# A change to a kernel

A Trainium2 kernel in raw Bass. Each change is traced through the code before it is run; then its result is given, and at the end why.

## The inputs

From the reference program:

~~~python
kernel_name = 'mk_xattn_seq_d1_seqx_r2_e184a8'
~~~

The reference program's inputs, by name, type and shape:

~~~text
x: float32 [2, 2048, 640]
ctx_2048: float32 [2, 154, 1024]
L0_xattn_Wq: float32 [640, 640]
L0_xattn_Wk: float32 [640, 1024]
L0_xattn_Wv: float32 [640, 1024]
L0_xattn_Wk_ip: float32 [640, 1024]
L0_xattn_Wv_ip: float32 [640, 1024]
L0_xattn_Wo: float32 [640, 640]
L0_xattn_bo: float32 [640]
~~~

## The kernel

This version passes the check below. Lines that stand in the diff are not repeated here, as marked.

~~~python
from contextlib import ExitStack
import numpy as np
import concourse.bass as bass
from concourse import mybir
ACT = mybir.ActivationFunctionType
ALU = mybir.AluOpType
AXIS = mybir.AxisListType
F32 = mybir.dt.float32
F32R = mybir.dt.float32r
P = 128
BATCHES, SEQ, C, CTX_C = 2, 2048, 640, 1024
HEADS, KEYS, BRANCHES = 20, 77, 2
D = C // HEADS
SCALE = float(np.float32(1.0) / np.sqrt(np.float32(D)))
GROUP = P // D
# ... lines 16 to 35 stand in the diff
class Unit:
    def __init__(self, t, c):
        carry, c = divmod(c, GROUPS * BATCHES)
        self.t, self.c = t + carry, c
        self.batch, self.g = divmod(c, GROUPS)
        self.slot = c % 2
        self.fixed = isinstance(self.t, int)
    def plus(self, k):
        return Unit(self.t, self.c + k)
    def tile_plus(self, k):
        return Unit(self.t, self.c - self.g + k * GROUPS)
    def number(self, scale=1, plus=0):
        return self.t * (GROUPS * BATCHES * scale) + (self.c * scale + plus)
    def tile(self, scale=1, plus=0):
        return self.t * (BATCHES * scale) + (self.batch * scale + plus)
    def uses_of_slot(self, scale=1):
        return self.t * (GROUPS * BATCHES // 2 * scale) + (self.c // 2 + 1) * scale
    def exists(self):
        return not self.fixed or 0 <= self.t < STEPS
def wait(eng, sem, value):
    if not isinstance(value, int) or value > 0:
        eng.wait_ge(sem, value)
def build(nc, x_d, ctx_d, wq_d, wk_d, wv_d, wo_d, bo_d, out_d):
    with ExitStack() as stack:
        def sbuf(name, shape, dt=F32, scope=stack):
            return scope.enter_context(nc.sbuf_tensor(name, shape, dt))
        def psum(name):
            return stack.enter_context(nc.psum_tensor(name, [P, 512], F32))
        def sem(name):
            return stack.enter_context(nc.semaphore(name))
        wq_hi = sbuf("wq_hi", [P, GROUPS, C], F32R)
        wo_hi = sbuf("wo_hi", [P, GROUPS, C], F32R)
        with ExitStack() as raw:
            wq_raw = sbuf("wq_raw", [P, GROUPS, C], scope=raw)
            wo_raw = sbuf("wo_raw", [P, GROUPS, C], scope=raw)
# ... lines 71 to 93 stand in the diff
        attn_hi = sbuf("attn_hi", [P, BATCHES, GROUPS, N], F32R)
        attn_lo = sbuf("attn_lo", [P, BATCHES, GROUPS, N], F32R)
        res = sbuf("res", [P, GROUPS, N])
        y = sbuf("y", [P, 2, N])
        q_ps = psum("q_ps")
        x_ps = psum("x_ps")
# ... lines 100 to 107 stand in the diff
        ctx_loaded = [[sem(f"ctx_loaded{br}_{n}") for n in range(len(PIECES))] for br in range(BRANCHES)]
        wk_loaded = [[sem(f"wk_loaded{br}_{n}") for n in range(len(PIECES))] for br in range(BRANCHES)]
        wv_loaded = [[sem(f"wv_loaded{br}_{n}") for n in range(len(PIECES))] for br in range(BRANCHES)]
# ... lines 111 to 135 stand in the diff
        y_added = sem("y_added")
        last_added = sem("last_added")
        attn_hi_done, attn_lo_done = sem("attn_hi_done"), sem("attn_lo_done")
        res_loaded = [sem(f"res_loaded{m}") for m in range(GROUPS)]
# ... lines 140 to 162 stand in the diff
        @block.sync
        def _(sp):
            def pieces(weights, br, loaded, parts=range(len(PIECES)), with_ctx=False):
                w = stage[br][:].rearrange("p (k c) -> p k c", k=CTX_CHUNKS)
                for n in parts:
                    first, end = PIECES[n]
                    if with_ctx:
                        sp.dma_start(ctx[:, br, first:end], ctx_d[:, br, first:end]).then_inc(ctx_loaded[br][n], DMA)
                    sp.dma_start(w[:, first:end], weights[br, :, first:end]).then_inc(loaded[br][n], DMA)
            pieces(wk_d, 0, wk_loaded, with_ctx=True)
            pieces(wk_d, 1, wk_loaded, with_ctx=True)
            sp.wait_ge(k_acc, 1)
            pieces(wv_d, 0, wv_loaded, range(3))
            sp.dma_start(wq_raw[:], wq_d).then_inc(wq_loaded, DMA)
            pieces(wv_d, 0, wv_loaded, range(3, 4))
            sp.dma_start(x_raw[:], x_d[0, 0]).then_inc(x_loaded, DMA)
            pieces(wv_d, 0, wv_loaded, range(4, len(PIECES)))
            sp.dma_start(bo[:], bo_d).then_inc(bo_loaded, DMA)
            sp.wait_ge(k_acc, 2)
            pieces(wv_d, 1, wv_loaded)
            sp.wait_ge(x_lo_done, 1)
            sp.dma_start(x_raw[:], x_d[0, 1]).then_inc(x_loaded, DMA)
            sp.dma_start(wo_raw[:], wo_d).then_inc(wo_loaded, DMA)
            def store(c):
                wait(sp, y_added, c.number(1, 1))
                sp.dma_start(out_d[c.t, c.batch, :, c.g, :], res[:, c.g, :]).then_inc(stored, DMA)
            def load_residual(c):
                wait(sp, stored, c.number(DMA, (1 - GROUPS) * DMA))
                if c.fixed and c.number() == 0:
                    sp.wait_ge(v_acc, BRANCHES)
                sp.dma_start(res[:, c.g, :], x_d[c.t, c.batch, :, c.g, :]).then_inc(res_loaded[c.g], DMA)
            def emit(u):
                ahead, old, new = u.tile_plus(2), u.plus(-OUT_LAG - 2), u.plus(GROUPS - OUT_LAG - 3)
                if new.exists() and not (new.fixed and new.number() >= LAST.number()):
                    load_residual(new)
                if old.exists():
                    store(old)
                if u.g == 2 and ahead.exists():
                    wait(sp, x_lo_done, u.tile(1, 2))
                    sp.dma_start(x_raw[:], x_d[ahead.t, ahead.batch]).then_inc(x_loaded, DMA)
            emit.engine = sp
            stages(emit)
            for m in (-3, -2):
                store(LAST.plus(m))
            for n, c in enumerate(LAST_CHUNKS):
                sp.wait_ge(last_added, n + 1)
                sp.dma_start(out_d[c.t, c.batch, :, c.g, :], last_place(c)).then_inc(stored, DMA)
            sp.wait_ge(stored, TILES * GROUPS * DMA)
        @block.gpsimd
        def _(pool):
            nc.gpsimd.memset(ident[:], 0.0).then_inc(consts, 1)
# ... lines 214 to 246 stand in the diff
                nc.gpsimd.tensor_tensor(res[:, c.g, :], y[:, c.slot, :], res[:, c.g, :], ALU.add).then_inc(y_added, 1)
# ... lines 248 to 282 stand in the diff
                nc.scalar.activation(x_hi[:, u.batch], x_raw[:], ACT.Copy).then_inc(x_hi_done, 1)
            def add_bias(c):
                wait(act, out_ready, c.number(1, 1))
# ... lines 286 to 307 stand in the diff
                    split_x(ahead)
            def weight_high(hi, raw, loaded, done):
                act.wait_ge(loaded, DMA)
                nc.scalar.activation(hi, raw, ACT.Copy).then_inc(done, 1)
            def keep_keys(item):
                br, g = divmod(item, GROUPS)
                act.wait_ge(k_acc, br + 1)
                nc.scalar.activation(keys[:, g, :, br, :],
                                     k_banks[br][g % 2][:, group_cols(g)].rearrange("p (b n) -> p b n", b=BATCHES),
# ... lines 317 to 397 stand in the diff
                if c.number() < LAST.number():
                    dve.wait_ge(res_loaded[c.g], c.tile(DMA, DMA))
# ... lines 400 to 440 stand in the diff
        @block.tensor
        def _(pe):
            LAST_CHUNK = PASSES * (GROUPS - 1)
            def product_step(n, out, hi, lo, moving_hi, moving_lo):
                kind, k = divmod(n, GROUPS - 1) if n < LAST_CHUNK else (n - LAST_CHUNK, GROUPS - 1)
                return nc.tensor.matmul(out, (lo if kind == 1 else hi)(k), (moving_lo if kind == 2 else moving_hi)(k),
                                        start=(n == 0), stop=(n == STEPS_OF_PRODUCT - 1), skip_group_check=True)
            def project_q(u, first=0, end=STEPS_OF_PRODUCT):
                if not u.exists():
                    return
                cols = slice(u.g * P, (u.g + 1) * P)
                if first == 0:
                    if u.g == 0:
                        wait(pe, x_lo_done, u.tile(1, 1))
                    wait(pe, q_done, u.number())
                for n in range(first, end):
                    done = product_step(n, q_ps[:, 0:N], lambda k: wq_hi[:, k, cols], lambda k: wq_lo[:, k, cols],
                                        lambda k: x_hi[:, u.batch, k, :], lambda k: x_lo[:, u.batch, k, :])
                if end == STEPS_OF_PRODUCT:
# ... lines 460 to 495 stand in the diff
                out_chunk(c, x_ps, first, end)
            def out_chunk(c, bank, first=0, end=STEPS_OF_PRODUCT):
                cols = slice(c.g * P, (c.g + 1) * P)
                for n in range(first, end):
                    if c.g == 0 and n == 0:
                        wait(pe, attn_hi_done, c.number(1, GROUPS - 1))
                    if c.g == 0 and n == 2 * (GROUPS - 1):
                        wait(pe, attn_lo_done, c.number(1, GROUPS - 1))
                    if c.g == 0 and n == LAST_CHUNK:
                        wait(pe, attn_hi_done, c.number(1, GROUPS))
                    if c.g == 0 and n == STEPS_OF_PRODUCT - 1:
                        wait(pe, attn_lo_done, c.number(1, GROUPS))
                    done = product_step(n, bank[:, 0:N], lambda k: wo_hi[:, k, cols], lambda k: wo_lo[:, k, cols],
                                        lambda k: attn_hi[:, c.batch, k, :], lambda k: attn_lo[:, c.batch, k, :])
                if end == STEPS_OF_PRODUCT:
                    done.then_inc(out_ready, 1)
            def end_last_tiles():
                final = LAST.plus(GROUPS - 1)
                chunks = [(bank[:, 0:N], slice(m * P, (m + 1) * P)) for m, bank in enumerate(last_out[1:])]
                def grow(k, some=chunks):
                    pe.wait_ge(attn_hi_done, LAST.number(1, k + 1))
                    for out, cols in some:
                        for w in (wo_hi, wo_lo):
                            nc.tensor.matmul(out, w[:, k, cols], attn_hi[:, LAST.batch, k, :],
                                             start=(k == 0 and w is wo_hi), stop=False, skip_group_check=True)
                    pe.wait_ge(attn_lo_done, LAST.number(1, k + 1))
                    for out, cols in some:
                        done = nc.tensor.matmul(out, wo_hi[:, k, cols], attn_lo[:, LAST.batch, k, :], start=False,
                                                stop=(k == GROUPS - 1), skip_group_check=True)
                    if k == GROUPS - 1:
                        done.then_inc(out_ready, 1)
# ... lines 527 to 558 stand in the diff
                w = stage[br][:].rearrange("p (k c) -> p k c", k=CTX_CHUNKS)
                for k in chunks:
                    for n, (first, _) in enumerate(PIECES):
                        if k == first:
                            pe.wait_ge(ctx_loaded[br][n], DMA)
                            pe.wait_ge(weights_loaded[br][n], DMA)
                    for g in range(GROUPS):
                        done = nc.tensor.matmul(banks[g % 2][:, group_cols(g)], w[:, k, g * P:(g + 1) * P],
                                                ctx[:, br, k].rearrange("p b n -> p (b n)"), start=(k == 0 and g < 2),
# ... lines 568 to 584 stand in the diff
                nc.tensor.matmul(x_ps[:, 0:P], ident[:], ident[:], start=True, stop=True)
            for br in range(BRANCHES):
                project_ctx(k_banks[br], wk_loaded, br, range(CTX_CHUNKS), k_acc)
            project_ctx(v_banks, wv_loaded, 0, range(CTX_CHUNKS), v_acc)
            pe.wait_ge(k_done, K_ITEMS)
            first = Unit(0, 0)
            def project_ip_values(first_chunk, end):
                project_ctx(v_banks, wv_loaded, 1, range(first_chunk, end), v_acc)
            for n in range(2):
                pe.wait_ge(v_kept[n], 1)
            project_ip_values(0, 2)
            pe.wait_ge(wq_lo_done, 1)
            project_q(first)
            project_ip_values(2, 3)
            scores(first)
            project_ip_values(3, 5)
# ... lines 601 to 616 stand in the diff
    from concourse.bass_utils import run_bass_kernel_spmd
    def chunked(w):
        w = np.asarray(w)
        return np.ascontiguousarray(w.T.reshape(w.shape[1] // P, P, w.shape[0]).transpose(1, 0, 2))
    x = np.asarray(x)
    ctx = np.asarray(ctx_2048)
    arrays = {
        "x_in": np.ascontiguousarray(x.reshape(BATCHES, STEPS, N, GROUPS, P).transpose(1, 0, 4, 3, 2)),
        "ctx_in": np.ascontiguousarray(ctx.reshape(BATCHES, BRANCHES, KEYS, CTX_CHUNKS, P).transpose(4, 1, 3, 0, 2)),
        "wq_in": chunked(L0_xattn_Wq),
        "wk_in": np.stack([chunked(L0_xattn_Wk), chunked(L0_xattn_Wk_ip)]),
        "wv_in": np.stack([chunked(L0_xattn_Wv), chunked(L0_xattn_Wv_ip)]),
        "wo_in": chunked(L0_xattn_Wo),
        "bo_in": np.ascontiguousarray(np.asarray(L0_xattn_bo).reshape(GROUPS, P).T),
    }
    nc = bacc.Bacc("TRN2", target_bir_lowering=False, num_devices=1)
    args = [nc.dram_tensor(name, a.shape, mybir.dt.from_np(a.dtype), kind="ExternalInput").ap()
            for name, a in arrays.items()]
    out = nc.dram_tensor("y_out", (STEPS, BATCHES, P, GROUPS, N), F32, kind="ExternalOutput").ap()
    build(nc, *args, out)
    y = run_bass_kernel_spmd(nc, [arrays], core_ids=[0]).results[0]["y_out"]
    return np.ascontiguousarray(y.transpose(1, 0, 4, 3, 2)).reshape(BATCHES, SEQ, C)
~~~

## The check

Each version is built for the chip and then run in the instruction-level simulator with its race detector on. The run must end, and the outputs must be finite and agree with the reference within bounds. A version can fail by a data race, a semaphore race, a deadlock, NaN or inf, wrong values, a read of memory that it has not written, or a refusal by the build. The simulator fills memory that was never written with NaN and refuses most reads of bytes that still belong to an earlier tile.

## Change 1, to the kernel above

~~~diff
--- before.py
+++ after.py
@@ -16,20 +16,20 @@
 GROUPS = C // P
 CTX_CHUNKS = CTX_C // P
 N = 256
-SUB = N // P
 TILES = BATCHES * SEQ // N
 STEPS = TILES // BATCHES
 UNITS = TILES * GROUPS
-BLK = BRANCHES * KEYS
-REST = D
-MAIN = BLK - REST
-VALUES = 2 * BATCHES
+WIDTH = D
+WIDTHS = KEYS // WIDTH + 1
+PADDED = WIDTHS * WIDTH
+HALVES = 2
+ROWS = P // HALVES
+SPANS = N // ROWS
 PASSES = 3
 STEPS_OF_PRODUCT = PASSES * GROUPS
 OUT_LAG = 6
 Q_AHEAD = 2
 PAIR = 2
-HALF = D // 2
 WARM_UP = 7
 PIECES = [(0, 1), (1, 2), (2, 4), (4, 6), (6, 8)]
 DMA = 16
@@ -71,23 +71,19 @@
         wq_lo = sbuf("wq_lo", [P, GROUPS, C], F32R)
         wo_lo = sbuf("wo_lo", [P, GROUPS, C], F32R)
         keys = sbuf("keys", [P, GROUPS, BATCHES, BRANCHES, KEYS])
-        v = sbuf("v", [P, GROUPS, VALUES, P])
-        v_chan = sbuf("v_chan", [P, GROUPS, BATCHES, BRANCHES, KEYS])
-        v_rest = sbuf("v_rest", [P, GROUPS, BATCHES, GROUP, REST])
+        v = sbuf("v", [P, GROUPS, BATCHES, WIDTHS, P])
+        v_chan = sbuf("v_chan", [P, GROUPS, BATCHES, WIDTHS, HALVES, BRANCHES, WIDTH])
         bo = sbuf("bo", [P, GROUPS])
         ident = sbuf("ident", [P, P])
-        head_rows = sbuf("head_rows", [P, GROUP])
         x_raw = sbuf("x_raw", [P, GROUPS, N])
         x_hi = sbuf("x_hi", [P, BATCHES, GROUPS, N], F32R)
         x_lo = sbuf("x_lo", [P, BATCHES, GROUPS, N], F32R)
         q = sbuf("q", [P, 2, N])
-        row_max = sbuf("row_max", [P, GROUP, SUB * BRANCHES])
-        row_sum = sbuf("row_sum", [P, GROUP, SUB * BRANCHES])
-        row_inv = sbuf("row_inv", [P, 2, GROUP * SUB, BRANCHES])
-        probs = sbuf("probs", [P, 2, GROUP, SUB, BLK])
-        rest = sbuf("rest", [P, SUB, GROUP, REST])
-        p_main = sbuf("p_main", [P, GROUP, N])
-        p_rest = sbuf("p_rest", [P, N])
+        row_neg = sbuf("row_neg", [P, GROUP, SPANS])
+        row_sum = sbuf("row_sum", [P, GROUP, SPANS])
+        row_inv = sbuf("row_inv", [P, 2, GROUP, SPANS])
+        probs = sbuf("probs", [P, 2, GROUP, SPANS, PADDED])
+        turned = sbuf("turned", [P, 2, GROUP, SPANS, PADDED])
         with ExitStack() as before:
             stage = [sbuf(f"stage{i}", [P, CTX_CHUNKS * C], scope=before) for i in range(BRANCHES)]
             ctx = sbuf("ctx", [P, BRANCHES, CTX_CHUNKS, BATCHES, KEYS], scope=before)
@@ -100,8 +96,7 @@
         s_ps = stack.enter_context(nc.psum_tensor("s_ps", [P, GROUP, 512], F32))
         b_ps = [s_ps[:, 0, :], s_ps[:, 1, :]]
         a_ps = [s_ps[:, 2, :], s_ps[:, 3, :]]
-        pv_ps = psum("pv_ps")
-        main_ps = psum("main_ps")
+        pv_ps = stack.enter_context(nc.psum_tensor("pv_ps", [P, HALVES, 512], F32))
         x_loaded = sem("x_loaded")
         wq_loaded, wo_loaded = sem("wq_loaded"), sem("wo_loaded")
         bo_loaded = sem("bo_loaded")
@@ -111,25 +106,23 @@
         wq_hi_done, wq_lo_done = sem("wq_hi_done"), sem("wq_lo_done")
         wo_hi_done, wo_lo_done = sem("wo_hi_done"), sem("wo_lo_done")
         consts = sem("consts")
-        head_rows_done = sem("head_rows_done")
+        padded = sem("padded")
         k_acc = sem("k_acc")
         k_done = sem("k_done")
         v_acc = sem("v_acc")
         v_kept = [sem(f"v_kept{n}") for n in range(2)]
-        v_rest_done = sem("v_rest_done")
         v_turned = sem("v_turned")
-        v_done = sem("v_done")
-        p_zeroed = sem("p_zeroed")
+        v_placed = [sem(f"v_placed{n}") for n in range(2)]
         x_hi_done, x_lo_done = sem("x_hi_done"), sem("x_lo_done")
         q_acc = sem("q_acc")
         q_done = sem("q_done")
-        s_ready, s_drained = sem("s_ready"), sem("s_drained")
+        s_ready = sem("s_ready")
         max_done = sem("max_done")
-        exp_done = sem("exp_done")
+        direct_done = sem("direct_done")
+        sub_done, exp_done = sem("sub_done"), sem("exp_done")
         sum_done, inv_done = sem("sum_done"), sem("inv_done")
-        p_done, rest_done = sem("p_done"), sem("rest_done")
-        main_turned, rest_turned = sem("main_turned"), sem("rest_turned")
-        main_kept, rest_kept = sem("main_kept"), sem("rest_kept")
+        p_done = sem("p_done")
+        p_turned = sem("p_turned")
         pv_ready = sem("pv_ready")
         out_ready = sem("out_ready")
         y_done = sem("y_done")
@@ -140,23 +133,42 @@
         stored = sem("stored")
         K_ITEMS = BRANCHES * GROUPS
         k_banks = [a_ps, b_ps]
-        v_banks = [pv_ps, main_ps]
-        turn_banks = [x_ps, pv_ps, main_ps]
+        v_banks = [pv_ps[:, 0, :], pv_ps[:, 1, :]]
+        turn_banks = [x_ps, *v_banks]
+        V_ITEMS = GROUPS * BATCHES
         def rows_of(j):
             return slice(j * D, (j + 1) * D)
         def group_cols(g):
             return slice(g // 2 * BATCHES * KEYS, (g // 2 + 1) * BATCHES * KEYS)
+        def heads_of(half):
+            return slice(half * PAIR, (half + 1) * PAIR)
+        def by_span(weighted):
+            return weighted.rearrange("p h (s c) -> p h s c", c=WIDTH)
+        def in_halves(attn):
+            return attn.rearrange("p (s h c) -> p h s c", h=HALVES, c=WIDTH)
+        def copy_values(copy, n, br):
+            groups = GROUPS // 2 + 1 - n
+            held = v_banks[n][:, 0:groups * BATCHES * KEYS].rearrange("p (g b n) -> p g b n", g=groups, b=BATCHES)
+            for w in range(WIDTHS):
+                size = min(WIDTH, KEYS - w * WIDTH)
+                for h in range(HALVES):
+                    done = copy(v_chan[:, n::2, :, w, h, br, 0:size], held[:, :, :, w * WIDTH:w * WIDTH + size])
+            done.then_inc(v_kept[n], 1)
         LAST = Unit(STEPS - 1, GROUPS)
         last_out = [x_ps, s_ps[:, 0, :], s_ps[:, 1, :], s_ps[:, 2, :], s_ps[:, 3, :], q_ps]
         LAST_CHUNKS = [LAST.plus(m) for m in range(-1, GROUPS)]
         def last_place(c):
             return x_raw[:, c.g, :] if c.number() >= LAST.number() else res[:, c.g, :]
         block = stack.enter_context(nc.Block())
-        def stages(emit, first=0):
+        def stages(emit, first=0, unrolled=False):
             def pair(t, first=0):
                 for c in range(first, GROUPS * BATCHES):
                     emit(Unit(t, c))
             pair(0, first)
+            if unrolled:
+                for t in range(1, STEPS):
+                    pair(t)
+                return
             with emit.engine.Fori(1, STEPS - 1) as t:
                 pair(t)
             pair(STEPS - 1)
@@ -214,33 +226,17 @@
             pool.wait_ge(consts, 1)
             nc.gpsimd.affine_select(out=ident[:], in_=ident[:], compare_op=ALU.not_equal, fill=1.0, base=0,
                                     pattern=[[-1, P]], channel_multiplier=1).then_inc(consts, 1)
+            nc.gpsimd.memset(v_chan[:], 0.0).then_inc(padded, 1)
+            nc.gpsimd.memset(probs[:], 0.0).then_inc(padded, 1)
             def split_x(u):
                 wait(pool, x_hi_done, u.tile(1, 1))
                 nc.gpsimd.tensor_tensor(x_lo[:, u.batch], x_raw[:], x_hi[:, u.batch].bitcast(F32),
                                         ALU.subtract).then_inc(x_lo_done, 1)
-            def normalise(u):
-                wait(pool, inv_done, u.number(1, 1))
-                rows = probs[:, u.slot].rearrange("p j s n -> p (j s) n")
-                for br, keys in enumerate((slice(0, KEYS), slice(KEYS, MAIN))):
-                    size = keys.stop - keys.start
-                    nc.gpsimd.tensor_tensor(rows[:, :, keys], rows[:, :, keys], row_inv[:, u.slot, :, br].unsqueeze(2)
-                                            .broadcast_to([P, GROUP * SUB, size]), ALU.mult).then_inc(p_done, 1)
-            def normalise_rest(u):
-                shape = [P, SUB, GROUP, REST]
-                wait(pool, rest_turned, u.number())
-                nc.gpsimd.tensor_tensor(rest[:], probs[:, u.slot, :, :, MAIN:].rearrange("p j s n -> p s j n"),
-                                        row_inv[:, u.slot, :, 1].rearrange("p (j s) -> p s j", s=SUB).unsqueeze(3)
-                                        .broadcast_to(shape), ALU.mult).then_inc(rest_done, 1)
-            def rest_of_values(g):
-                if g == 0:
-                    for n in range(2):
-                        pool.wait_ge(v_kept[n], BRANCHES)
-                    pool.wait_ge(head_rows_done, 1)
-                shape = [P, BATCHES, GROUP, REST]
-                nc.gpsimd.tensor_tensor(v_rest[:, g], v_chan[:, g].rearrange("p b r n -> p b (r n)")[:, :, MAIN:]
-                                        .unsqueeze(2).broadcast_to(shape),
-                                        head_rows[:].unsqueeze(1).unsqueeze(3).broadcast_to(shape), ALU.mult
-                                        ).then_inc(v_rest_done, 1)
+            def normalise(u, half):
+                wait(pool, inv_done, u.number(2, half + 1))
+                rows = probs[:, u.slot, heads_of(half), :, 0:KEYS]
+                inv = row_inv[:, u.slot, heads_of(half)].unsqueeze(3).broadcast_to([P, PAIR, SPANS, KEYS])
+                nc.gpsimd.tensor_tensor(rows, rows, inv, ALU.mult).then_inc(p_done, 1)
             def add_residual(c):
                 wait(pool, y_done, c.number(1, 1))
                 wait(pool, res_loaded[c.g], c.tile(DMA, DMA))
@@ -248,35 +244,36 @@
             def emit(u):
                 ahead, last, chunk = u.tile_plus(1), u.plus(-1), u.plus(-OUT_LAG - 1)
                 if last.exists():
-                    normalise(last)
-                    normalise_rest(last)
+                    for half in range(2):
+                        normalise(last, half)
                 if chunk.exists():
                     add_residual(chunk)
                 if u.g == 1 and ahead.exists() and not (u.fixed and u.number() == 1):
                     split_x(ahead)
             split_x(Unit(0, 0))
             split_x(Unit(0, GROUPS))
-            for g in range(GROUPS):
-                rest_of_values(g)
             emit.engine = pool
             stages(emit)
-            normalise(LAST.plus(GROUPS - 1))
-            normalise_rest(LAST.plus(GROUPS - 1))
+            for half in range(2):
+                normalise(LAST.plus(GROUPS - 1), half)
             add_residual(LAST.plus(-2))
         @block.scalar
         def _(act):
             def keep_q(u):
                 wait(act, q_acc, u.number(1, 1))
                 nc.scalar.activation(q[:, u.slot, :], q_ps[:, 0:N], ACT.Copy).then_inc(q_done, 1)
-            def exp(u, half):
-                heads = slice(half * PAIR, (half + 1) * PAIR)
-                wait(act, s_drained, u.number(2, half + 1))
-                nc.scalar.activation(probs[:, u.slot, heads], probs[:, u.slot, heads], ACT.Exp).then_inc(exp_done, 1)
-            def keep_main(u, s):
-                wait(act, main_turned, u.number(SUB, s + 1))
-                nc.scalar.activation(p_main[0:MAIN, :, s * P:(s + 1) * P],
-                                     main_ps[0:MAIN].rearrange("p (j n) -> p j n", j=GROUP), ACT.Copy
-                                     ).then_inc(main_kept, 1)
+            def exp_direct(u):
+                wait(act, max_done, u.number(2, 1))
+                for j in range(PAIR):
+                    for i in range(SPANS):
+                        done = nc.scalar.activation(probs[:, u.slot, j, i, 0:KEYS], s_ps[:, j, i * KEYS:(i + 1) * KEYS],
+                                                    ACT.Exp, bias=row_neg[:, j, i:i + 1],
+                                                    accum_out=row_sum[:, j, i:i + 1])
+                done.then_inc(direct_done, 1)
+            def exp(u):
+                wait(act, sub_done, u.number(1, 1))
+                rows = probs[:, u.slot, heads_of(1), :, 0:KEYS]
+                nc.scalar.activation(rows, rows, ACT.Exp).then_inc(exp_done, 1)
             def split_x(u):
                 wait(act, x_loaded, u.tile(DMA, DMA))
                 wait(act, q_acc, u.number(1, -GROUPS))
@@ -286,22 +283,16 @@
                 nc.scalar.activation(y[:, c.slot, :], x_ps[:, 0:N], ACT.Identity, bias=bo[:, c.g:c.g + 1]).then_inc(y_done, 1)
             def attn_high(u):
                 wait(act, pv_ready, u.number(1, 1))
-                nc.scalar.activation(attn_hi[:, u.batch, u.g, :], pv_ps[:, 0:N], ACT.Copy).then_inc(attn_hi_done, 1)
+                nc.scalar.activation(in_halves(attn_hi[:, u.batch, u.g, :]), by_span(pv_ps[:, :, 0:P]), ACT.Copy).then_inc(attn_hi_done, 1)
             def emit(u):
-                ahead, nxt, last = u.tile_plus(2), u.plus(Q_AHEAD), u.plus(-1)
+                ahead, nxt = u.tile_plus(2), u.plus(Q_AHEAD)
                 chunk = u.plus(-OUT_LAG)
                 if u.plus(-2).exists():
                     attn_high(u.plus(-2))
-                exp(u, 0)
-                if chunk.exists():
-                    exp(u, 1)
-                    keep_main(last, 0)
-                else:
-                    keep_main(last, 0)
-                    exp(u, 1)
+                exp_direct(u)
+                exp(u)
                 if nxt.exists():
                     keep_q(nxt)
-                keep_main(last, 1)
                 if chunk.exists():
                     add_bias(chunk)
                 if u.g == GROUPS - 1 and ahead.exists():
@@ -317,81 +308,76 @@
                                      ACT.Copy, scale=SCALE).then_inc(k_done, 1)
             def keep_v(br):
                 act.wait_ge(v_acc, br + 1)
-                nc.scalar.activation(v_chan[:, 0::2, :, br, :],
-                                     v_banks[0][:, 0:3 * BATCHES * KEYS].rearrange("p (g b n) -> p g b n", g=3, b=BATCHES),
-                                     ACT.Copy).then_inc(v_kept[0], 1)
-            def place_v(g):
-                act.wait_ge(v_turned, g + 1)
-                nc.scalar.activation(v[:, g], turn_banks[g % 3][:].rearrange("p (i c) -> p i c", i=VALUES),
-                                     ACT.Copy).then_inc(v_done, 1)
+                copy_values(lambda out, held: nc.scalar.activation(out, held, ACT.Copy), 0, br)
+            def place_v(i):
+                act.wait_ge(v_turned, i + 1)
+                g, b = divmod(i, BATCHES)
+                nc.scalar.activation(v[:, g, b].rearrange("p w c -> p (w c)"), turn_banks[i % 3][:, 0:WIDTHS * P],
+                                     ACT.Copy).then_inc(v_placed[0], 1)
             act.wait_ge(consts, 2)
             for item in range(K_ITEMS):
                 keep_keys(item)
             weight_high(wq_hi[:], wq_raw[:], wq_loaded, wq_hi_done)
             split_x(Unit(0, 0))
+            act.wait_ge(padded, 2)
             keep_v(0)
             keep_q(Unit(0, 0))
-            for half in range(2):
-                exp(Unit(0, 0), half)
+            exp_direct(Unit(0, 0))
+            exp(Unit(0, 0))
             keep_q(Unit(0, 1))
             split_x(Unit(0, GROUPS))
             for k in range(3):
                 weight_high(wo_hi[:, k], wo_raw[:, k], wo_loaded, wo_hi_done)
             keep_v(1)
-            for g in range(GROUPS):
-                place_v(g)
-            for half in range(2):
-                exp(Unit(0, 1), half)
+            exp_direct(Unit(0, 1))
+            exp(Unit(0, 1))
             keep_q(Unit(0, 2))
-            act.wait_ge(p_zeroed, 1)
-            keep_main(Unit(0, 0), 0)
+            for i in range(0, V_ITEMS, 2):
+                place_v(i)
             for k in range(3, GROUPS):
                 weight_high(wo_hi[:, k], wo_raw[:, k], wo_loaded, wo_hi_done)
             keep_q(Unit(0, 3))
-            keep_main(Unit(0, 0), 1)
             act.wait_ge(bo_loaded, DMA)
             emit.engine = act
             stages(emit, 2)
             attn_high(LAST.plus(GROUPS - 2))
-            for s in range(SUB):
-                keep_main(LAST.plus(GROUPS - 1), s)
             attn_high(LAST.plus(GROUPS - 1))
         @block.vector
         def _(dve):
-            nc.vector.memset(p_main[96:P], 0.0).then_inc(p_zeroed, 1)
-            dve.wait_ge(consts, 2)
-            nc.vector.tensor_reduce(head_rows[:], ident[:].rearrange("p (j d) -> p j d", j=GROUP), AXIS.X, ALU.add
-                                    ).then_inc(head_rows_done, 1)
             def weight_low(hi, raw, lo, hi_done, count, done):
                 dve.wait_ge(hi_done, count)
                 nc.vector.tensor_tensor(lo, raw, hi.bitcast(F32), ALU.subtract).then_inc(done, 1)
-            def by_row(scores):
-                return scores.rearrange("p j (q n) -> p j q n", n=KEYS)
-            def find_max(u):
-                wait(dve, s_ready, u.number(1, 1))
-                nc.vector.tensor_reduce(row_max[:], by_row(s_ps[:, :, 0:SUB * BLK]), AXIS.X, ALU.max
+            def scores_of(half):
+                return s_ps[:, heads_of(half), 0:SPANS * KEYS].rearrange("p j (i n) -> p j i n", n=KEYS)
+            def find_max(u, half):
+                if half == 0:
+                    wait(dve, s_ready, u.number(1, 1))
+                nc.vector.tensor_reduce(row_neg[:, heads_of(half)], scores_of(half), AXIS.X, ALU.max, negate=True
                                         ).then_inc(max_done, 1)
-            def take_max(u, half):
+            def take_max(u):
+                wait(dve, max_done, u.number(2, 2))
+                nc.vector.tensor_tensor(probs[:, u.slot, heads_of(1), :, 0:KEYS], scores_of(1),
+                                        row_neg[:, heads_of(1)].unsqueeze(3).broadcast_to([P, PAIR, SPANS, KEYS]),
+                                        ALU.add).then_inc(sub_done, 1)
+            def turn(u, half):
+                wait(dve, p_done, u.number(2, half + 1))
+                nc.vector.transpose(turned[:, u.slot, heads_of(half)].rearrange("p j i n -> p (j i n)"),
+                                    probs[:, u.slot, heads_of(half)].rearrange("p j i n -> p (j i n)")
+                                    ).then_inc(p_turned, 1)
+            def invert(u, half):
                 if half == 0:
-                    wait(dve, max_done, u.number(1, 1))
-                heads = slice(half * PAIR, (half + 1) * PAIR)
-                nc.vector.tensor_tensor(by_row(probs[:, u.slot, heads].rearrange("p j s n -> p j (s n)")),
-                                        by_row(s_ps[:, heads, 0:SUB * BLK]),
-                                        row_max[:, heads].unsqueeze(3).broadcast_to([P, PAIR, SUB * BRANCHES, KEYS]),
-                                        ALU.subtract).then_inc(s_drained, 1)
-            def invert(u):
-                wait(dve, exp_done, u.number(2, 2))
-                nc.vector.tensor_reduce(row_sum[:], by_row(probs[:, u.slot].rearrange("p j s n -> p j (s n)")),
-                                        AXIS.X, ALU.add).then_inc(sum_done, 1)
-                wait(dve, sum_done, u.number(1, 1))
-                nc.vector.reciprocal(row_inv[:, u.slot].rearrange("p (j s) r -> p j (s r)", j=GROUP), row_sum[:]).then_inc(inv_done, 1)
+                    wait(dve, direct_done, u.number(1, 1))
+                else:
+                    wait(dve, exp_done, u.number(1, 1))
+                    nc.vector.tensor_reduce(row_sum[:, heads_of(1)], probs[:, u.slot, heads_of(1), :, 0:KEYS],
+                                            AXIS.X, ALU.add).then_inc(sum_done, 1)
+                    wait(dve, sum_done, u.number(1, 1))
+                nc.vector.reciprocal(row_inv[:, u.slot, heads_of(half)], row_sum[:, heads_of(half)]).then_inc(inv_done, 1)
             def attn_low(u):
                 wait(dve, attn_hi_done, u.number(1, 1))
-                nc.vector.tensor_tensor(attn_lo[:, u.batch, u.g, :], pv_ps[:, 0:N],
-                                        attn_hi[:, u.batch, u.g, :].bitcast(F32), ALU.subtract).then_inc(attn_lo_done, 1)
-            def keep_rest(u):
-                wait(dve, rest_turned, u.number(1, 1))
-                nc.vector.tensor_copy(p_rest[:], pv_ps[:, N:2 * N]).then_inc(rest_kept, 1)
+                nc.vector.tensor_tensor(in_halves(attn_lo[:, u.batch, u.g, :]), by_span(pv_ps[:, :, 0:P]),
+                                        in_halves(attn_hi[:, u.batch, u.g, :].bitcast(F32)), ALU.subtract
+                                        ).then_inc(attn_lo_done, 1)
             def finish_last(n):
                 c = LAST_CHUNKS[n]
                 dve.wait_ge(out_ready, c.number(1, 1))
@@ -400,41 +386,44 @@
                 nc.vector.scalar_tensor_tensor(out=last_place(c), in0=last_out[n][:, 0:N], scalar=bo[:, c.g:c.g + 1],
                                                in1=last_place(c), op0=ALU.add, op1=ALU.add).then_inc(last_added, 1)
             def emit(u):
-                find_max(u)
-                for half in range(2):
-                    take_max(u, half)
                 if u.plus(-2).exists():
                     attn_low(u.plus(-2))
-                invert(u)
-                keep_rest(u.plus(-1))
+                for half in range(2):
+                    find_max(u, half)
+                take_max(u)
+                if u.plus(-1).exists():
+                    for half in range(2):
+                        turn(u.plus(-1), half)
+                for half in range(2):
+                    invert(u, half)
             def low_weights(first, end):
                 for k in range(first, end):
                     weight_low(wo_hi[:, k], wo_raw[:, k], wo_lo[:, k], wo_hi_done, k + 1, wo_lo_done)
             def keep_v(br):
                 dve.wait_ge(v_acc, br + 1)
-                nc.vector.tensor_copy(v_chan[:, 1::2, :, br, :],
-                                      v_banks[1][:, 0:2 * BATCHES * KEYS].rearrange("p (g b n) -> p g b n", g=2, b=BATCHES)
-                                      ).then_inc(v_kept[1], 1)
+                copy_values(nc.vector.tensor_copy, 1, br)
+            def place_v(i):
+                dve.wait_ge(v_turned, i + 1)
+                g, b = divmod(i, BATCHES)
+                nc.vector.tensor_copy(v[:, g, b].rearrange("p w c -> p (w c)"), turn_banks[i % 3][:, 0:WIDTHS * P]
+                                      ).then_inc(v_placed[1], 1)
             weight_low(wq_hi[:], wq_raw[:], wq_lo[:], wq_hi_done, 1, wq_lo_done)
+            dve.wait_ge(padded, 2)
             keep_v(0)
-            find_max(Unit(0, 0))
-            for half in range(2):
-                take_max(Unit(0, 0), half)
-            invert(Unit(0, 0))
+            emit(Unit(0, 0))
             low_weights(0, 3)
             keep_v(1)
-            find_max(Unit(0, 1))
-            for half in range(2):
-                take_max(Unit(0, 1), half)
-            invert(Unit(0, 1))
+            emit(Unit(0, 1))
+            for i in range(1, V_ITEMS, 2):
+                place_v(i)
             low_weights(3, GROUPS)
-            keep_rest(Unit(0, 0))
             dve.wait_ge(bo_loaded, DMA)
             emit.engine = dve
             stages(emit, 2)
             finish_last(0)
             attn_low(LAST.plus(GROUPS - 2))
-            keep_rest(LAST.plus(GROUPS - 1))
+            for half in range(2):
+                turn(LAST.plus(GROUPS - 1), half)
             attn_low(LAST.plus(GROUPS - 1))
             for n in range(1, len(LAST_CHUNKS)):
                 finish_last(n)
@@ -460,36 +449,30 @@
                     done.then_inc(q_acc, 1)
             def scores(u):
                 wait(pe, q_done, u.number(1, 1))
-                wait(pe, s_drained, u.number(2))
-                for s in range(SUB):
+                wait(pe, direct_done, u.number())
+                wait(pe, sub_done, u.number())
+                for i in range(SPANS):
                     for j in range(GROUP):
-                        done = nc.tensor.matmul(s_ps[:, j, s * BLK:(s + 1) * BLK],
-                                                q[rows_of(j), u.slot, s * P:(s + 1) * P],
-                                                keys[rows_of(j), u.g, u.batch].rearrange("p r n -> p (r n)"),
-                                                start=True, stop=True, skip_group_check=True)
+                        for a in range(GROUP):
+                            h, br = divmod(a, BRANCHES)
+                            first = i * ROWS + h * WIDTH
+                            done = nc.tensor.matmul(s_ps[rows_of(a), j, i * KEYS:(i + 1) * KEYS],
+                                                    q[rows_of(j), u.slot, first:first + WIDTH],
+                                                    keys[rows_of(j), u.g, u.batch, br, :],
+                                                    start=True, stop=True, skip_group_check=True)
                 done.then_inc(s_ready, 1)
-            def turn_main(u, s):
-                if s == 0:
-                    wait(pe, p_done, u.number(BRANCHES, BRANCHES))
-                wait(pe, main_kept, u.number(SUB, s))
-                for j in range(GROUP):
-                    done = nc.tensor.transpose(main_ps[0:MAIN, j * P:(j + 1) * P], probs[:, u.slot, j, s, 0:MAIN], ident[:])
-                done.then_inc(main_turned, 1)
-            def turn_rest(u):
-                wait(pe, rest_done, u.number(1, 1))
+            def weigh_values(u):
+                wait(pe, p_turned, u.number(2, 2))
                 wait(pe, attn_lo_done, u.number())
-                for s in range(SUB):
-                    done = nc.tensor.transpose(pv_ps[:, N + s * P:N + (s + 1) * P],
-                                               rest[:, s].rearrange("p j i -> p (j i)"), ident[:])
-                done.then_inc(rest_turned, 1)
-            def weigh_values(u):
-                wait(pe, main_kept, u.number(SUB, SUB))
-                wait(pe, rest_kept, u.number(1, 1))
-                for j in range(GROUP):
-                    nc.tensor.matmul(pv_ps[rows_of(j), 0:N], v[:, u.g, u.batch, rows_of(j)], p_main[:, j, :],
-                                     start=True, stop=False, skip_group_check=True)
-                nc.tensor.matmul(pv_ps[:, 0:N], v[:, u.g, BATCHES + u.batch, :], p_rest[:], start=False, stop=True,
-                                 skip_group_check=True).then_inc(pv_ready, 1)
+                for w in range(WIDTHS):
+                    for h in range(HALVES):
+                        rows = slice(h * ROWS, (h + 1) * ROWS)
+                        for j in range(GROUP):
+                            done = nc.tensor.matmul(by_span(pv_ps[rows_of(j), :, 0:P])[:, h],
+                                                    v[rows, u.g, u.batch, w, rows_of(j)],
+                                                    turned[rows, u.slot, j, :, w * WIDTH:(w + 1) * WIDTH],
+                                                    start=(w == 0), stop=(w == WIDTHS - 1), skip_group_check=True)
+                done.then_inc(pv_ready, 1)
             def project_out(c, first=0, end=STEPS_OF_PRODUCT):
                 if first == 0:
                     wait(pe, y_done, c.number())
@@ -527,32 +510,22 @@
                 pe.wait_ge(y_done, LAST.number(1, -1))
                 out_chunk(LAST_CHUNKS[0], x_ps)
                 weigh_values(final.plus(-1))
-                turn_main(final, 0)
-                pe.wait_ge(s_drained, 2 * UNITS)
-                grow(0)
-                turn_main(final, 1)
-                turn_rest(final)
-                grow(1)
+                pe.wait_ge(direct_done, UNITS)
+                pe.wait_ge(sub_done, UNITS)
+                for k in range(GROUPS - 1):
+                    grow(k)
                 weigh_values(final)
                 for chunk in chunks:
-                    for k in range(2, GROUPS):
-                        grow(k, [chunk])
+                    grow(GROUPS - 1, [chunk])
             def emit(u):
-                last, chunk = u.plus(-1), u.plus(-OUT_LAG)
-                scores(u)
+                chunk = u.plus(-OUT_LAG)
                 if u.plus(-2).exists():
                     weigh_values(u.plus(-2))
+                scores(u)
                 if u.plus(Q_AHEAD).exists():
                     project_q(u.plus(Q_AHEAD))
-                    turn_main(last, 0)
-                    if chunk.exists():
-                        project_out(chunk)
-                else:
-                    project_out(chunk, 0, 8)
-                    turn_main(last, 0)
-                    project_out(chunk, 8)
-                turn_main(last, 1)
-                turn_rest(last)
+                if chunk.exists():
+                    project_out(chunk)
                 if u.fixed and u.number() == OUT_LAG - 1:
                     pe.wait_ge(wo_lo_done, GROUPS)
             def project_ctx(banks, weights_loaded, br, chunks, done_sem):
@@ -568,17 +541,16 @@
                                                 stop=(k == CTX_CHUNKS - 1), skip_group_check=True)
                     if k == CTX_CHUNKS - 1:
                         done.then_inc(done_sem, 1)
-            def turn_v(g):
-                pe.wait_ge(v_rest_done, g + 1)
-                if g >= 3:
-                    pe.wait_ge(v_done, g - 2)
-                bank = turn_banks[g % 3]
-                for b in range(BATCHES):
-                    nc.tensor.transpose(bank[:, b * P:(b + 1) * P],
-                                        v_chan[:, g, b].rearrange("p r n -> p (r n)")[:, 0:P], ident[:])
-                for b in range(BATCHES):
-                    done = nc.tensor.transpose(bank[:, (BATCHES + b) * P:(BATCHES + b + 1) * P],
-                                               v_rest[:, g, b].rearrange("p j i -> p (j i)"), ident[:])
+            def turn_v(i):
+                g, b = divmod(i, BATCHES)
+                if i == 0:
+                    for n in range(2):
+                        pe.wait_ge(v_kept[n], BRANCHES)
+                if i >= 3:
+                    pe.wait_ge(v_placed[(i - 3) % 2], (i - 3) // 2 + 1)
+                for w in range(WIDTHS):
+                    done = nc.tensor.transpose(turn_banks[i % 3][:, w * P:(w + 1) * P],
+                                               v_chan[:, g, b, w].rearrange("p h r k -> p (h r k)"), ident[:])
                 done.then_inc(v_turned, 1)
             pe.wait_ge(consts, 2)
             for _ in range(WARM_UP):
@@ -601,16 +573,14 @@
             project_q(first.plus(1))
             project_ip_values(5, CTX_CHUNKS)
             scores(first.plus(1))
-            for g in range(GROUPS):
-                turn_v(g)
             project_q(first.plus(2))
-            pe.wait_ge(v_done, GROUPS)
-            turn_main(first, 0)
+            for i in range(V_ITEMS):
+                turn_v(i)
             project_q(first.plus(3))
-            turn_main(first, 1)
-            turn_rest(first)
+            for n in range(2):
+                pe.wait_ge(v_placed[n], V_ITEMS // 2)
             emit.engine = pe
-            stages(emit, 2)
+            stages(emit, 2, unrolled=True)
             end_last_tiles()
 def kernel(x, ctx_2048, L0_xattn_Wq, L0_xattn_Wk, L0_xattn_Wv, L0_xattn_Wk_ip, L0_xattn_Wv_ip, L0_xattn_Wo, L0_xattn_bo):
     import concourse.bacc as bacc
~~~

### Trace

1. The diff, in order.
- Constants: WIDTH 32, WIDTHS 77//32+1 = 3, PADDED 96, HALVES 2, ROWS 64, SPANS 4.
- SBUF: `v`, `v_chan` and `probs` reshaped; `turned` and `row_neg` new; `rest`, `p_main`, `p_rest`, `v_rest`, `head_rows` gone.
- PSUM: `pv_ps` takes two banks, replacing `pv_ps` and `main_ps`.
- Semaphores: `padded`, `v_placed`, `direct_done`, `sub_done`, `p_turned` new.
- Helpers `by_span`, `in_halves`, `copy_values`; `stages` gets `unrolled`.
- Pool: two memsets, `normalise` per half. ACT: `exp_direct`, `exp`, even `place_v`. DVE: negated maxima, `turn`, `invert` per half, odd `place_v`. PE: 32x32 score tiles, new `weigh_values`, `turn_v` over 10 items, a new tail.

2. Space. `wq_lo` and `wo_lo` follow the closed `raw` scope: weights 4 x 12800 = 51200. keys 6160; v 15360; v_chan 15360; row tensors 256; probs 12288; turned 12288; bo, ident, x_raw, x_hi, x_lo, q about 28180; stages and ctx 50816. The sum is about 191.9 KB against about 208 KiB usable. PSUM: 4 + 2 + q_ps + x_ps = 8 banks. Both fit.

3. Values layout. `copy_values` with n=0 gives 3 groups, n=1 gives 2; sizes are 32, 32, 13, so keys 0..76 are all copied. `v_chan[:, g, b, w]` flattens (h r k) to 128 columns; transposed, row h*64+br*32+k holds key w*32+k of branch br. Are the 19 pad keys defined? `memset(v_chan[:], 0.0)` and `memset(probs[:], 0.0)` each raise `padded`; ACT and DVE both wait for 2 before their first copy. PE transposes only after `v_kept[n]` reaches 2, hence after the memsets.

4. Scores layout. For a = (h, br), output rows a*32.. use q columns i*64+h*32.., so a partition is (h, br, token) and the free position is (j, i, key), ending at 308 of 512. `transpose` on [128, 768] turns 32x32 blocks where they stand, which the Trainium skill describes as a grid of independently transposed blocks. `turned[a*32+k, j, i, w*32+token]` then matches v's row h*64+br*32+k. Contraction over 64 rows sums both branches, each already divided by its own sum. Output bank h, column s*32+c, is token s*64+h*32+c, exactly `"p (s h c) -> p h s c"`. The values agree.

5. PE tile rules. Does a bank get writes from two row tiles? In `scores`, row tile j writes only bank j; in `weigh_values`, row half h writes only bank h. The Trainium skill's PSUM page limits two open groups per bank x quadrant: at w=0 each (h, j) starts once in its own bank x quadrant, and w=1,2 add to the same columns. No clearing crosses groups. Start partitions are 0/32/64/96 and 0/64.

6. Drain of `s_ps`. `scores(u)` waits `direct_done >= u` and `sub_done >= u`. Removing `s_drained` could expose `find_max`: half 0 precedes `exp_direct` through max_done 2u+1, and half 1 precedes `take_max` through 2u+2. ACT reads banks 0,1 while DVE reads banks 2,3, so they do not collide. DVE's half 0 read of banks 0,1 has completed by the ACT wait.

7. Row tensors. `row_neg` is rewritten only after s_ready u+2, hence after direct_done and sub_done u+1. `row_sum[:, 0:2]` from `accum_out` at u+1 is gated by max_done of u+1, raised after `invert(u)` on the FIFO DVE. The half 1 reduce writes heads 2,3 and the reciprocal waits `sum_done`. For the eight activations only the last increments; ScalarE is strict FIFO. `bias=-max` gives exp(s-max) for half 0; half 1 adds the same negated value before `exp`.

8. Slots. probs slot at u+2: ACT waits max_done of u+2, which DVE issues after `turn(u)` in emit(u+1). `row_inv` slot at u+2: `invert(u+2)` follows `turn(u+1)`, which waits p_done 2(u+1)+1 and +2, so `normalise(u)` has ended. turned slot: `turn(u+2)` in emit(u+3) follows `attn_low(u+1)`, whose chain runs through pv_ready u+2, after weigh(u). pv_ps: weigh(u) waits attn_lo_done u, and the low part follows the high part.

9. Turn banks. Item i uses bank i%3 and waits `v_placed[(i-3)%2] >= (i-3)//2+1`: i=3 wants ACT count 1, i=4 DVE count 1, i=9 ACT count 4 (item 6, the fourth even one). Before emit(2), PE waits 5 and 5. Each semaphore has one incrementing engine. Items 0..2 follow both v_kept counts.

10. Startup trips. PE scores(0) -> DVE emit(0) max, sub -> ACT exp -> DVE invert(0). ACT keep_q(1), then split_x(5) lets Pool reach emit(1): normalise(0) needs inv_done 1,2, present. PE scores(1) needs direct_done 1, sub_done 1. DVE emit(1): turn(0) needs p_done 2. Could invert(1) stall it? ACT's exp(1) needs only sub_done 2, raised before turn(0). PE issues project_q(2) before turn_v, so ACT keep_q(2) passes and place_v starts. project_q(3) needs q_done 3. No cycle.

11. Middle trip u=6: weigh(4) needs p_turned 10, from DVE emit(5), and attn_lo_done 4. scores(6) needs q_done 7. project_out(0) needs attn hi/lo counts up to 5; ACT and DVE emit(6) begin with unit 4. attn_hi for unit 10 is written after weigh(10) in PE emit(12), past project_out(4) in emit(10). Ordered.

12. Unrolling. STEPS is 8, `range(1, STEPS)` covers t=1..7, so PE sees units 2..79 with integer waits equal to the loop values of the others.

13. Tail. PE: out_chunk(74); weigh(78) needs p_turned 158 (DVE emit(79)) and attn_lo_done 78. `direct_done` and `sub_done` reach 80. grow(3) needs attn hi and lo 79: DVE passes finish_last(0) on out_ready 75, then attn_low(78). turn(79) needs p_done 160 from Pool; weigh(79) needs 160 turns. grow(4) needs 80, 80, supplied after weigh(79). Each final chunk increments out_ready for 76..80.

14. Operands. The new elementwise operands have at most three free dimensions; Pool touches SBUF only; PSUM writes are fp32 from PE; `tensor_tensor` has one PSUM input. Acceptance of `negate=True` and of a wide fp32 DVE transpose is not shown by any printed line, and nothing speaks against either.

15. Weighing. No fault was reached. The riskiest new access is ACT's `exp_direct` overwriting probs and row_sum while DVE may still read them; `wait(act, max_done, u.number(2, 1))`, with turn and invert earlier on the DVE queue, closes it. The forecast is a pass, with leftover doubt on builder details.

Verdict before the run: it passes the check (chance of passing: 83 in 100).

### Result

The version failed with a data race.

~~~text
RaceCondition: Single-core race (core 0)
WRITE(y) without proper synchronization with prior op READ(y) which is Pool instruction #27, but this WRITE is only synchronized with Pool instructions through #26.
Prior Instruction I-379 :  PL TensorTensor wait:S[res_loaded0]>=16 out=[dt.float32@res_set:[[1280, 128], [1, 256]]] in=[dt.float32@y_set:[[512, 128], [1, 256]], dt.float32@res_set:[[1280, 128], [1, 256]]] op=AluOpType.add  update:S[y_added]++1
Current Instruction I-852 : ACT Activation wait:S[out_ready]>=3 out=[dt.float32@y_set:[[512, 128], [1, 256]]] in=[dt.float32@x_ps_set:[[512, 128], [1, 256]], dt.float32@bo_set+2:[[5, 128], [1, 1]], 1, 0] func=ActivationFunctionType.Identity  update:S[y_done]++1
~~~

## Trying a fix

In the message Pool's add at `res_loaded0` >= 16 reads `y` as instruction #27; it is `add_residual` of chunk 0. ACT's write at `out_ready` >= 3 is `add_bias` of chunk 2, same slot, ordered only through #26. ACT reaches it in `emit(8)`. Its `max_done` 17 follows DVE's `turn(6)`, which waits `p_done` 14, raised by `normalise(6, 1)`. Pool issues `add_residual` of chunk 0 just after that, in `emit(7)`. Previously `keep_main(last, 1)` waited for turned probabilities of unit 7, normalised in Pool's `emit(8)`, after that add. Change 1 removed `keep_main` and supplied no other order. Before writing chunk c, ACT needs the adds through c-2: `y_added` >= c-1. A wait at the write serves startup, loop and last trips without reordering Pool's work.

~~~diff
--- before.py
+++ after.py
@@ -280,4 +280,5 @@
                 nc.scalar.activation(x_hi[:, u.batch], x_raw[:], ACT.Copy).then_inc(x_hi_done, 1)
             def add_bias(c):
+                wait(act, y_added, c.number(1, -1))
                 wait(act, out_ready, c.number(1, 1))
                 nc.scalar.activation(y[:, c.slot, :], x_ps[:, 0:N], ACT.Identity, bias=bo[:, c.g:c.g + 1]).then_inc(y_done, 1)
~~~

Chunks 0 and 1 skip the wait; chunk 2 waits for 1, and chunk 73 for 72. Pool supplies c-1 in the emit before ACT's, from older `y_done`, `inv_done` and residual loads, so no cycle appears. Later `y_added` increments follow the counted ones on Pool's queue, so no semaphore race is expected. Recounting `probs`, `turned`, `row_inv` and `attn_hi` reuse found no sibling. A fault first reached in the loop or tail is the leftover risk. Chance of passing: 86 in 100.

The patched version passed the check.

The run confirms that the added wait orders the reuse of `y` and that no second fault hid behind it in the simulator; the patched version was not run on a chip. It cures the fault with the order needed: ACT gives up running ahead of Pool's add of chunk c-2. Moving `add_residual(chunk)` before the two `normalise` calls in Pool's `emit` is another place to mend, not run.

## Why change 1 failed

`y` has two slots, so the write of chunk c may start only when chunk c-2 has been read. Before the change the order came indirectly, and on two paths. For chunk 2, PE issued `turn_main(last, 0)`, which waits for unit 7's `p_done`, before it ended `project_out(chunk)`, so `out_ready` carried the order; `keep_main(last, 1)` carried it too. After the change `out_ready` for chunk 2 reaches only as far as unit 6's `p_done`, through `weigh_values(u.plus(-2))`, and that does not cover the add of chunk 0. The rule comes from the Trainium skill's overview: engines run independently, and unsynced concurrent access to the same memory is a real hazard. On a chip a late Pool could read chunk c's data.

The trace in hindsight. No step visited `y`. Step 1 did not list that `keep_main` left ACT's `emit`, and the waits on `main_turned` were never followed to what else they ordered. Step 8 covered only the `probs`, `row_inv`, `turned` and `pv_ps` reuse. Step 11 traced chunk order through the attn buffers and ended "Ordered." without the two-slot `y` buffer. The unprinted assumption was that unchanged `add_bias` and `add_residual` stayed ordered.

Setting Pool's `emit(7)` (`normalise(last, half)` twice, then `add_residual(chunk)`) beside ACT's `emit(8)` would have shown it: neither `exp_direct(u)`, nor `attn_high(u.plus(-2))`, nor the wait on `out_ready` reaches past unit 6's `p_done`. Step 15's forecast of a pass and its choice of riskiest access were therefore wrong. The byte sum, the turn-bank counts and the tail counts hold on a recount.

To carry over. When a change removes a stage with its waits, list every reused buffer, unchanged ones included, whose reuse was ordered only through those waits, and recount how far the remaining chain reaches on the reader's queue.
